# A change to a kernel

A Trainium2 kernel in raw Bass. Each change is traced through the code before it is run; then its result is given, and at the end why.

## The inputs

The reference program's inputs, by name, type and shape:

~~~text
x: float32 [15625, 64]
src: int32 [250000]
dst: int32 [250000]
edge_weight: float32 [250000]
L1_gnn_W_self1: float32 [64, 64]
L1_gnn_W_neigh1: float32 [64, 64]
L1_gnn_b1: float32 [64]
L1_gnn_W_self2: float32 [64, 64]
L1_gnn_W_neigh2: float32 [64, 64]
L1_gnn_b2: float32 [64]
~~~

## The kernel

This version passes the check below. Parts that the changes do not touch are left out, as marked.

~~~python
from contextlib import ExitStack
import numpy as np
import concourse.bass as bass
from concourse import mybir
F32 = mybir.dt.float32
I32 = mybir.dt.int32
U16 = mybir.dt.uint16
BF16 = mybir.dt.bfloat16
ALU = mybir.AluOpType
ACT = mybir.ActivationFunctionType
AX = mybir.AxisListType
P = 128
N, D, E = 15625, 64, 250000
LIGHT, SAGE = 3, 2
LAYERS = LIGHT + SAGE
EPS = 1e-5
SB = 2
BN = SB * P
NB = -(-N // BN)
G = NB * SB
WHOLE = N // P
NPAD = G * P
ROWS = -(-E // P)
FULL = E // P
LAST = E - FULL * P
CH = 16
BODY = 2 * CH
ITEMS = -(-(ROWS + NB - 1) // BODY) * BODY
RCH = -(-ROWS // CH)
SETS = -(-ITEMS // P)
SLOTS = SETS * P
RING = P
SEMS = 2 * CH
HOTS = 8
LOOKAHEAD = 4
BANKS = 4
COUNT_P, COUNT_F = 125, E // 125
DVE_COUNTS = 33
TABLES_AT = 5
BUFS = 4
NOWHERE = 1 << 20
DB = 4
STEPS = G // DB
Q = 4
PART = [0, 32, 64, 96, G]
assert RCH % 2 == 1 and STEPS % 2 == 1 and ROWS % SEMS == 2 and RING >= NB + 4 * CH
XNODES = 3
TOTAL = 2
def build_program(nc, x, src, dst, edge_weight, w_self1, w_neigh1, b1, w_self2, w_neigh2, b2, out):
    table = [x] + [nc.dram_tensor(f"table{l}", (NPAD, D), F32, kind="Internal").ap() for l in range(1, LAYERS)]
    table_p = [None] + [t.rearrange("(p g) d -> p g d", p=P) for t in table[1:]]
    edges = nc.dram_tensor("edges", (SLOTS, 2 * P), I32, kind="Internal").ap()
    edges_a = edges.rearrange("r (a e) -> r a e", a=2)
    by_block = nc.dram_tensor("by_block", (3 * E, 1), I32, kind="Internal").ap()
    by_block_a = by_block.rearrange("(a e) o -> a (e o)", a=3)
    ctx = ExitStack()
    with ctx:
        def sb(name, shape, dt=F32):
            return ctx.enter_context(nc.sbuf_tensor(name, shape, dt))
        def ps(name, shape, dt=F32):
            return ctx.enter_context(nc.psum_tensor(name, shape, dt))
        def sem(name):
            return ctx.enter_context(nc.semaphore(name))
        nodes = sb("nodes", [P, 4, G, D])
# ... lines 65 to 69 left out
        edge_c = sb("edge_c", [P, 2, CH, 2])
        msg = sb("msg", [P, RING, D + 1])
        hot = sb("hot", [P, HOTS, BN])
        ident = sb("ident", [P, P])
        ones = sb("ones", [P, P])
        zero = sb("zero", [P, 1])
        weights = sb("weights", [P, 2, D])
        bias = sb("bias", [1, 2, DB, D])
        count = sb("count", [P, NB + 1])
        edge_at = sb("edge_at", [P, NB + 1])
        edge_i = sb("edge_i", [P, NB + 1], I32)
        row_i = sb("row_i", [P, NB + 1], I32)
        row_at = sb("row_at", [P, NB + 1])
# ... lines 83 to 100 left out
        row_of = sb("row_of", [P, SETS], I32)
        held_i = sb("held_i", [P, SETS], I32)
        regs_f = sb("regs_f", [P, 3, SETS])
        pick = sb("pick", [P, BUFS], I32)
        rstd = sb("rstd", [P, G])
        sum_f = sb("sum_f", [P, G])
        rdeg = sb("rdeg", [P, G])
        both = sb("both", [P, 2, DB, 2 * D])
        bothT = sb("bothT", [P, 2, DB * P])
        rows = both[:, :, :, :].rearrange("p h g d -> p (h g d)").bitcast(I32).rearrange(
            "p (h a e) -> p h a e", h=BUFS, a=2)
        rowf = bothT[:, 0, :].rearrange("p (h e) -> p h e", h=BUFS)
        iota_i = bothT[:, 1, 0:BN].bitcast(I32)
        regs_i = bothT[0:3 * SETS, 1, BN:BN + P // 2].bitcast(U16)
        room = nodes[:, 1, :, :].rearrange("p g d -> p (g d)")
        dst_i = room[0:COUNT_P, 0:COUNT_F].bitcast(I32)
        dst_f = room[0:COUNT_P, COUNT_F:2 * COUNT_F]
        at = 2 * COUNT_F
        below = room[0:COUNT_P, at:at + COUNT_F // 2].bitcast(BF16)
        signs = room[0:COUNT_P, at + COUNT_F // 2:at + COUNT_F].bitcast(BF16)
# ... lines 121 to 132 left out
        before = hot[:, 0, 0:P]
# ... lines 134 to 143 left out
        sums = [ps(f"sums{i}", [P, 512]) for i in range(BANKS)]
        stage = [ps(f"stage{i}", [P, 512]) for i in range(3)]
        x_in, dst_in, par_in, tail_in, edges_out, src_in = (
            sem(n) for n in ("x_in", "dst_in", "par_in", "tail_in", "edges_out", "src_in"))
# ... lines 148 to 164 left out
        layer_in = sem("layer_in")
# ... lines 166 to 169 left out
        hot_ready = sem("hot_ready")
        items_done = sem("items_done")
        bank_free = sem("bank_free")
        deg_added, summed = sem("deg_added"), sem("summed")
        paced = sem("paced")
        centred, squared, var_set, std_set, normed = (sem(n) for n in ("centred", "squared", "var_set", "std_set", "normed"))
        mean_ready, node_ready, catT_ready = sem("mean_ready"), sem("node_ready"), sem("catT_ready")
        cat_T = sem("cat_T")
        dense_done, dense_out = sem("dense_done"), sem("dense_out")
        out_done = sem("out_done")
        block = ctx.enter_context(nc.Block())
        def steps(eng, body):
            with eng.Fori(0, STEPS // 2) as two:
                body(two * 2, 0)
                body(two * 2 + 1, 1)
            body(STEPS - 1, 0)
        def if_unsorted(eng):
            eng.wait_ge(order_known, 1)
            return eng.If(eng.value_load(unsorted_i[0:1, 0:1], min_val=0, max_val=E) > 0)
        def each_row(eng, body):
            with eng.Fori(0, FULL) as r:
                body(r, P)
            body(FULL, LAST)
        @block.sync
        def _(sp):
# ... lines 195 to 197 left out
            def load_src_rows(list_, signal):
                into = src_rows.rearrange("p (k e) -> p k e", k=SETS)
                r0 = (SETS - 1) * P
                sp.dma_start(into[:, 0:SETS - 1, :], list_[0:r0 * P].rearrange("(k p e) -> p k e", p=P, e=P)).then_inc(signal, 16)
                sp.dma_start(into[0:FULL - r0, SETS - 1, :], list_[r0 * P:FULL * P].rearrange("(r e) -> r e", e=P)).then_inc(signal, 16)
                sp.dma_start(into[FULL - r0:FULL - r0 + 1, SETS - 1, 0:LAST],
                             list_[FULL * P:E].rearrange("(r e) -> r e", r=1)).then_inc(signal, 16)
# ... lines 205 to 214 left out
            with if_unsorted(sp):
                def load(r, n):
                    for a, arr in enumerate((src, dst, edge_weight.bitcast(I32))):
                        sp.wait_ge(row_sorted, r + 1)
                        at = bass.ds(r * P, n)
                        sp.dma_start(edge_e[0:n, a:a + 1], arr[at].rearrange("(p o) -> p o", o=1)).then_inc(edge_in, 16)
                each_row(sp, load)
                sp.wait_ge(row_sorted, ROWS + 1)
# ... lines 223 to 228 left out
                sp.wait_ge(resorted, 16 * 7)
            sp.wait_ge(src_T, SETS // 4)
            sp.wait_ge(pads_set, 2)
            sp.dma_start(nodes[:, XNODES, 0:WHOLE, :], x[0:WHOLE * P, :].rearrange("(g p) d -> p g d", p=P)).then_inc(x_in, 16)
            sp.dma_start(nodes[0:N - WHOLE * P, XNODES, WHOLE, :], x[WHOLE * P:N, :]).then_inc(x_in, 16)
            for l, (ws, wn, b) in enumerate(((w_self1, w_neigh1, b1), (w_self2, w_neigh2, b2))):
                sp.dma_start(weights[0:D, l, :], ws).then_inc(par_in, 16)
                sp.dma_start(weights[D:2 * D, l, :], wn).then_inc(par_in, 16)
                for g in range(DB):
                    sp.dma_start(bias[:, l, g, :], b.rearrange("(r d) -> r d", r=1)).then_inc(par_in, 16)
            def relay(layer):
                def row(j, use):
                    sp.wait_ge(landed[j], use * 16)
                    sp.sem_inc(rows_landed, 1)
                uses = [len(range(j, ROWS, SEMS)) for j in range(SEMS)]
                with sp.Fori(0, ROWS // SEMS) as turn:
                    for j in range(SEMS):
                        row(j, turn + (layer * uses[j] + 1))
                for j in range(ROWS % SEMS):
                    row(j, (layer + 1) * uses[j])
            for l in range(LAYERS):
                relay(l)
                for q in range(Q):
                    if l == LIGHT - 1:
                        sp.wait_ge(normed, q + 1)
                        sp.dma_start(table_p[LIGHT][:, PART[q]:PART[q + 1], :],
                                     nodes[:, TOTAL, PART[q]:PART[q + 1], :]).then_inc(layer_in, 16)
                    if l == LIGHT:
                        sp.wait_ge(dense_out, 2 + PART[q + 1] // DB)
                        sp.dma_start(table_p[LIGHT + 1][:, PART[q]:PART[q + 1], :],
                                     nodes[:, XNODES, PART[q]:PART[q + 1], :]).then_inc(layer_in, 16)
                    if l == LIGHT + 1:
                        sp.wait_ge(normed, Q + q + 1)
                        g0, g1 = PART[q], min(PART[q + 1], WHOLE)
                        sp.dma_start(out[g0 * P:g1 * P, :].rearrange("(g p) d -> p g d", p=P),
                                     nodes[:, TOTAL, g0:g1, :]).then_inc(out_done, 16)
            sp.dma_start(out[WHOLE * P:N, :], nodes[0:N - WHOLE * P, TOTAL, WHOLE, :]).then_inc(out_done, 16)
            sp.wait_ge(out_done, 16 * (Q + 1))
            sp.wait_ge(layer_in, 16 * Q * (LAYERS - 1))
        @block.gpsimd
        def _(pool):
            pool.memset(src_rows[:, (SETS - 1) * P:SLOTS], 0).then_inc(pads_set, 1)
            for a, fill in enumerate((NOWHERE, 0)):
                pool.memset(tail[:, a, :], fill).then_inc(tail_set, 1)
            pool.memset(nodes[:, XNODES, WHOLE:G, :], 0.0).then_inc(pads_set, 1)
            pool.iota(iota_i, [[1, BN]], base=0, channel_multiplier=0).then_inc(iota_set, 1)
            pool.memset(ident[:, :], 0.0).then_inc(ident_set, 1)
            pool.wait_ge(ident_set, 1)
# ... lines 277 to 286 left out
                def scatter(r, n):
                    pool.wait_ge(placed, r + 1)
                    pool.sem_inc(paced, 1)
                    for a in range(3):
                        pool.indirect_dma_start(by_block, bass.IndirectOffsetOnAxis(place_i[0:n, a:a + 1], axis=0),
                                                edge_e[0:n, a:a + 1], None).then_inc(scattered[a], 16)
                    for a in range(3):
                        pool.wait_ge(scattered[a], r * 16 + 16)
                    pool.sem_inc(row_sorted, 1)
                each_row(pool, scatter)
                pool.wait_ge(resorted, 16 * 7)
            def gather_chunk(layer, c, q, first):
                pool.wait_ge(idx_ready, c + (layer * RCH + 1))
                if not first:
                    pool.wait_ge(items_done, c * CH + (layer * ITEMS + CH - RING + NB + HOTS))
                    pool.sem_inc(paced, 1)
                for j in range(CH if not isinstance(c, int) else min(CH, ROWS - c * CH)):
                    pool.indirect_dma_start(msg[:, q * CH + j, 0:D], None, table[layer],
                                            bass.IndirectOffsetOnAxis(index[:, q % 2, j:j + 1], axis=0)
                                            ).then_inc(landed[q % 2 * CH + j], 16)
            per = RING // CH
            for l in range(LAYERS):
# ... lines 309 to 312 left out
                if l == 0:
                    pool.wait_ge(edges_out, 48)
                    pool.wait_ge(rows_set, 1)
                    with pool.Fori(0, SETS // BUFS) as some:
                        for h in range(BUFS):
                            pool.wait_ge(tab_done, some * BUFS + (h + 1))
                            pool.tensor_copy(pick[:, h:h + 1], row_of[:, bass.ds(some * BUFS + h, 1)]).then_inc(picked, 1)
                            pool.wait_ge(picked, some * BUFS + (h + 1))
                            pool.sem_inc(paced, 1)
                            pool.indirect_dma_start(rows[:, h, :, :].rearrange("p a e -> p (a e)"), None, edges,
                                                    bass.IndirectOffsetOnAxis(pick[:, h:h + 1], axis=0)).then_inc(rows_in[h], 16)
                    for q in range(TABLES_AT, per):
                        gather_chunk(l, q, q, True)
                with pool.Fori(1, RCH // per) as turn:
                    for q in range(per):
                        gather_chunk(l, turn * per + q, q, False)
                for c in range(RCH // per * per, RCH):
                    gather_chunk(l, c, c % per, False)
                if l >= LIGHT:
                    src_of = TOTAL if l == LIGHT else XNODES
                    def copy(n, h):
                        pool.wait_ge(cat_T, n + ((l - LIGHT) * STEPS + 1))
                        pool.tensor_copy(both[:, h, :, 0:D], nodes[:, src_of, bass.ds(n * DB, DB), :]).then_inc(node_ready, 1)
                    steps(pool, copy)
        @block.tensor
        def _(pe):
            pe.wait_ge(falls_set, 1)
            nc.tensor.matmul(stage[2][:, 0:2], ones[:, :], falls[:, :], start=True, stop=True).then_inc(falls_sum, 1)
            with if_unsorted(pe):
                pe.wait_ge(sort_count, 1)
                nc.tensor.matmul(stage[0][:, 0:NB + 1], ones[:, :], count[:, :], start=True, stop=True).then_inc(ranked, 1)
                pe.wait_ge(before_set, 2)
                def rank_edges(r, n):
                    pe.wait_ge(inside_set, r + 1)
                    nc.tensor.matmul(stage[0][0:n, 0:NB], before[0:n, 0:n], inside[0:n, :], start=True, stop=True)
                    nc.tensor.matmul(stage[1][:, 0:NB], ones[0:n, :], inside[0:n, :], start=True, stop=True).then_inc(ranked, 1)
                each_row(pe, rank_edges)
            pe.wait_ge(ident_set, 2)
            for four in range(2 * SETS // 4):
                if four % (SETS // 4) == 0:
                    pe.wait_ge(src_done, 1 + four // (SETS // 4))
                rows_f = src_f if four < SETS // 4 else high.bitcast(F32)
                if four >= 2:
# ... lines 356 to 361 left out
            nc.tensor.matmul(stage[2][:, 0:NB + 1], ones[:, :], count[:, :], start=True, stop=True).then_inc(edge_sum, 1)
            pe.wait_ge(regs_ready, 1)
            nc.tensor.transpose(stage[2][0:3 * SETS, 0:P], regs_f[:, :, :].rearrange("p a k -> p (a k)"), ident[:, :]).then_inc(regs_T, 1)
            with pe.Fori(0, SETS // BUFS) as some:
                for h in range(BUFS):
                    pe.wait_ge(row_done, some * BUFS + (h + 1))
                    pe.wait_ge(tab_done, some * BUFS + (h + 1))
                    nc.tensor.transpose(sums[h][:, 0:P], rowf[:, h, :], ident[:, :])
                    nc.tensor.transpose(sums[h][:, P:2 * P], rows[:, h, 1, :].bitcast(F32), ident[:, :]).then_inc(row_T, 1)
            pe.wait_ge(regs_in, 48)
            flat = msg[:, :, :].rearrange("p r d -> p (r d)")
            def slots(at):
                return nc.values_load_multi_w_load_instructions(
                    item_regs[1:2, bass.ds(at, CH)], engines=[mybir.EngineType.PE], min_val=0, max_val=(RING - 1) * (D + 1),
                    skip_runtime_bounds_check_because="a slot is a row's low bits")[1]
            def rows_needed(at):
                return nc.values_load_multi_w_load_instructions(
                    item_regs[2:3, bass.ds(at + 3, CH // 4, 4)], engines=[mybir.EngineType.PE], min_val=1, max_val=ROWS)[1]
            def sum_layer(layer, width):
                with pe.Fori(0, ITEMS // BODY) as turn:
                    i = turn * BODY + layer * ITEMS
                    for h in range(2):
                        at = slots(turn * BODY + h * CH)
                        need = rows_needed(turn * BODY + h * CH)
                        for jj in range(CH):
                            j = h * CH + jj
                            if j % 4 == 0:
                                pe.wait_ge(rows_landed, need[jj // 4] + layer * ROWS)
                            if j % 2 == 0:
                                pe.wait_ge(bank_free, i + (j + 2))
                                pe.wait_ge(hot_ready, i + (j + 2))
                            for g in range(SB):
                                mm = nc.tensor.matmul(sums[j % BANKS][:, g * width:(g + 1) * width],
                                                      hot[:, j % HOTS, g * P:(g + 1) * P],
                                                      flat[:, bass.ds(at[jj], width)], start=True, stop=True)
                            mm.then_inc(items_done, 1)
            def dense(l):
                def turn_over(n, h):
                    t = n + l * STEPS
                    pe.wait_ge(mean_ready, t + 1)
                    pe.wait_ge(node_ready, t + 1)
                    pe.wait_ge(catT_ready, t + 1)
                    for g in range(DB):
                        tr = nc.tensor.transpose(stage[h][:, g * P:(g + 1) * P], both[:, h, g, :], ident[:, :])
                    tr.then_inc(cat_T, 1)
                def product(n, h):
                    t = n + l * STEPS
                    pe.wait_ge(catT_ready, t + 3)
                    pe.wait_ge(dense_out, t + 1)
                    nc.tensor.matmul(sums[h][:, 0:DB * D], ones[0:1, :], bias[:, l, :, :].rearrange("p g d -> p (g d)"),
                                     start=True, stop=False)
                    if l == 1:
                        nc.tensor.matmul(sums[h][:, 0:DB * D], ident[:, :],
                                         nodes[:, TOTAL, bass.ds(n * DB, DB), :].rearrange("p g d -> p (g d)"),
                                         start=False, stop=False)
                    for g in range(DB):
                        mm = nc.tensor.matmul(sums[h][:, g * D:(g + 1) * D], bothT[:, h, g * P:(g + 1) * P], weights[:, l, :],
                                              start=False, stop=g == DB - 1)
                    mm.then_inc(dense_done, 1)
                turn_over(0, 0)
                with pe.Fori(0, STEPS // 2) as two:
                    turn_over(two * 2 + 1, 1)
                    product(two * 2, 0)
                    turn_over(two * 2 + 2, 0)
                    product(two * 2 + 1, 1)
                product(STEPS - 1, 0)
            with pe.Fori(0, LIGHT) as l:
                sum_layer(l, D)
            sum_layer(LIGHT, D + 1)
            pe.wait_ge(par_in, 16 * 2 * (2 + DB))
            dense(0)
            sum_layer(LIGHT + 1, D)
            dense(1)
        @block.scalar
        def _(act):
            def node_row(n):
                return nodes[:, n, :, :].rearrange("p g d -> p (g d)")
            def clear(n):
                nc.scalar.activation(node_row(n), zero[:, 0:1].to_broadcast([P, G * D]), ACT.Copy).then_inc(cleared, 1)
            def src_columns(n):
                to = (src_x if n < SETS // 4 else src_t[:, :])
                c = n % (SETS // 4) * 512
                act.wait_ge(src_T, n + 1)
                nc.scalar.activation(to[:, c:c + 512], stage[n % 2][:, :], ACT.Copy).then_inc(src_tab, 1)
            def index_chunk(layer, c, h):
                act.wait_ge(rows_landed, c * CH + (layer * ROWS - CH + 1))
                nc.scalar.activation(index[:, h, :], (src_t[:, :] if layer else src_x)[:, bass.ds(c * CH, CH)],
                                     ACT.Copy).then_inc(idx_ready, 1)
            def index_chunks(layer, c0, c1):
                with act.Fori(c0 // 2, c1 // 2) as two:
                    index_chunk(layer, two * 2 + 1, 1)
                    index_chunk(layer, two * 2 + 2, 0)
# ... lines 454 to 477 left out
            for n in range(3):
                act.dma_start(item_regs[n:n + 1, :].rearrange("r (k p) -> r k p", k=SETS),
                              regs_i[n * SETS:(n + 1) * SETS, :]).then_inc(regs_in, 16)
            with act.Fori(0, SETS // BUFS) as some:
                for h in range(BUFS):
                    act.wait_ge(row_T, some * BUFS + (h + 1))
                    nc.scalar.activation(edge_t[:, bass.ds((some * BUFS + h) * P, P), :].rearrange("p c a -> p a c"),
                                         sums[h][:, 0:2 * P].rearrange("p (a c) -> p a c", a=2), ACT.Copy).then_inc(tab_done, 1)
            for c in range(early, RING // CH + 1):
                index_chunk(0, c, c % 2)
            def norm(n, squares, scale):
                for q in range(Q):
                    gs = slice(PART[q], PART[q + 1])
                    act.wait_ge(centred, n * Q + q + 1)
                    nc.scalar.activation(nodes[:, squares, gs, :], nodes[:, TOTAL, gs, :], ACT.Square).then_inc(squared, 1)
                for q in range(Q):
                    gs = slice(PART[q], PART[q + 1])
                    act.wait_ge(var_set, n * Q + q + 1)
                    nc.scalar.activation(rstd[:, gs], rstd[:, gs], ACT.Sqrt, scale=scale).then_inc(std_set, 1)
            def dense(l, to, func):
                def columns(n, h):
                    t = n + l * STEPS
                    act.wait_ge(cat_T, t + 3)
                    nc.scalar.activation(bothT[:, h, :], stage[h][:, :], ACT.Copy).then_inc(catT_ready, 1)
                def result(n, h):
                    act.wait_ge(dense_done, n + (l * STEPS + 1))
                    nc.scalar.activation(nodes[:, to, bass.ds(n * DB, DB), :],
                                         sums[h][:, 0:DB * D].rearrange("p (g d) -> p g d", g=DB), func).then_inc(dense_out, 1)
                columns(0, 0)
                with act.Fori(0, STEPS // 2) as two:
                    columns(two * 2 + 1, 1)
                    result(two * 2, 0)
                    columns(two * 2 + 2, 0)
                    result(two * 2 + 1, 1)
                result(STEPS - 1, 0)
            for l in range(LAYERS):
                if l:
                    act.wait_ge(rows_landed, l * ROWS)
                    nc.scalar.activation(index[:, 0, :], src_t[:, 0:CH], ACT.Copy).then_inc(idx_ready, 1)
                index_chunks(l, 0 if l else RING // CH, RCH)
                if l == 0:
                    act.wait_ge(tab_done, BUFS + SETS)
                    act.wait_ge(idx_ready, RCH)
                    clear(1)
                if l in (1, 2):
                    act.wait_ge(summed, l)
                    clear(l - 1)
                if l < LIGHT - 1:
                    for q in range(Q):
                        if q < Q - 1:
                            upto = act.value_load(item_at_i[0:1, PART[q + 1] // SB:PART[q + 1] // SB + 1], min_val=0, max_val=ITEMS)
                            act.wait_ge(bank_free, upto + (l * ITEMS + BANKS))
                        else:
                            act.wait_ge(bank_free, (l + 1) * ITEMS + BANKS)
                        act.dma_start(table_p[l + 1][:, PART[q]:PART[q + 1], :],
                                      nodes[:, l, PART[q]:PART[q + 1], :]).then_inc(layer_in, 16)
                if l == LIGHT - 1:
                    norm(0, XNODES, float((LIGHT + 1) ** 2))
                if l == LIGHT:
                    dense(0, XNODES, ACT.Relu)
                if l == LIGHT + 1:
                    dense(1, TOTAL, ACT.Copy)
                    norm(1, 0, 1.0)
        @block.vector
        def _(dve):
            chained = [0]
            def link(ins):
                chained[0] += 1
                ins.then_inc(dve_chain, 1)
                dve.wait_ge(dve_chain, chained[0])
            nc.vector.memset(ones[:, :], 1.0)
            nc.vector.memset(zero[:, :], 0.0)
            nc.vector.memset(degree[:, :], 0.0)
            nc.vector.memset(zeros_b[:, :], 0.0)
            nc.vector.memset(item_at[:, 0:1], 0.0)
            nc.vector.memset(msg[:, :, D:D + 1], 1.0)
            link(nc.vector.memset(count[:, :], 0.0))
            link(nc.vector.memset(count[0:COUNT_P, NB:NB + 1], float(COUNT_F)))
            dve.sem_inc(items_done, HOTS)
            dve.sem_inc(bank_free, BANKS)
            dve.sem_inc(tab_done, BUFS)
            for ready in (cat_T, catT_ready, dense_out):
                dve.sem_inc(ready, 2)
            link(nc.vector.memset(falls[:, :], 0.0))
            dve.wait_ge(dst_in, 16)
            link(nc.vector.tensor_copy(dst_f, dst_i))
            dve.sem_inc(starts_set, 1)
            link(nc.vector.tensor_tensor(below[:, 0:COUNT_F - 1], dst_f[:, 0:COUNT_F - 1], dst_f[:, 1:COUNT_F], ALU.is_gt))
# ... lines 566 to 577 left out
                def step(ins, base=None):
                    sorted_[0] += 1
                    ins.then_inc(sort_chain, 1)
                    dve.wait_ge(sort_chain, sorted_[0] if base is None else base + sorted_[0])
# ... lines 582 to 671 left out
            def columns(layer, at, chunk, h):
                nc.vector.tensor_copy(edge_c[:, h, :, :], edge_t[:, bass.ds(at, CH), :]).then_inc(cols_in, 1)
                dve.wait_ge(cols_in, chunk + (layer * (ITEMS // CH) + 1))
            def one_hot(j):
                c = edge_c[:, j // CH % 2, j % CH, :]
                nc.vector.tensor_scalar(hot[:, j % HOTS, :], iota_p[:, :], c[:, 0:1], c[:, 1:2],
                                        ALU.is_equal, ALU.mult).then_inc(hot_ready, 1)
            def add_layer(layer, to, degrees):
                width = D + 1 if degrees else D
                def body(turn, last):
                    i = turn * BODY + layer * ITEMS
                    for h in range(2):
                        groups = nc.values_load_multi_w_load_instructions(
                            item_regs[0:1, bass.ds(turn * BODY + h * CH, CH)], engines=[mybir.EngineType.DVE],
                            min_val=0, max_val=G - SB,
                            skip_runtime_bounds_check_because="a block's first group is below G by construction")[1]
                        for jj in range(CH):
                            j = h * CH + jj
                            ahead = j + LOOKAHEAD
                            if not (last and ahead >= BODY):
                                if ahead % CH == 0:
                                    columns(layer, turn * BODY + ahead, turn * 2 + ahead // CH, ahead // CH % 2)
                                if j % 2 == 0:
                                    dve.wait_ge(items_done, i + (ahead + 2))
                                one_hot(ahead)
                            if j % 2 == 0:
                                dve.wait_ge(items_done, i + (HOTS + j + 2))
                            dve.wait_ge(bank_free, i + (BANKS + j))
                            got = sums[j % BANKS][:, 0:SB * width].rearrange("p (g d) -> p g d", g=SB)
                            if degrees:
                                d = degree[:, bass.ds(groups[jj], SB)]
                                nc.vector.tensor_tensor(d, d, got[:, :, D], ALU.add).then_inc(deg_added, 1)
                            s = (nodes[:, to, bass.ds(groups[jj], SB), :] if isinstance(to, int) else
                                 nodes[:, bass.ds(to, 1), bass.ds(groups[jj], SB), :].rearrange("p l g d -> p (l g) d"))
                            nc.vector.tensor_tensor(s, s, got[:, :, 0:D], ALU.add).then_inc(bank_free, 1)
                columns(layer, 0, 0, 0)
                for k in range(LOOKAHEAD):
                    one_hot(k)
                with dve.Fori(0, ITEMS // BODY - 1) as turn:
                    body(turn, False)
                body(ITEMS // BODY - 1, True)
                dve.wait_ge(bank_free, (layer + 1) * ITEMS + BANKS)
            with dve.Fori(0, LIGHT - 1) as l:
                dve.wait_ge(cleared, l + 1)
                add_layer(l, l, False)
                nc.vector.tensor_tensor(nodes[:, TOTAL, :, :], nodes[:, TOTAL, :, :],
                                        nodes[:, bass.ds(l, 1), :, :].rearrange("p l g d -> p (l g) d"), ALU.add).then_inc(summed, 1)
                dve.wait_ge(summed, l + 1)
            add_layer(LIGHT - 1, TOTAL, False)
            def norm(n):
                def wide(v, q):
                    return v.unsqueeze(2).to_broadcast([P, PART[q + 1] - PART[q], D])
                for q in range(Q):
                    gs = slice(PART[q], PART[q + 1])
                    if n == 1:
                        dve.wait_ge(dense_out, 2 + STEPS + PART[q + 1] // DB)
                    link(nc.vector.tensor_reduce(sum_f[:, gs], nodes[:, TOTAL, gs, :], AX.X, ALU.add))
                    link(nc.vector.tensor_scalar(stage[2][:, gs], sum_f[:, gs], 1.0 / D, None, ALU.mult))
                    nc.vector.tensor_tensor(nodes[:, TOTAL, gs, :], nodes[:, TOTAL, gs, :], wide(stage[2][:, gs], q),
                                            ALU.subtract).then_inc(centred, 1)
                for q in range(Q):
                    gs = slice(PART[q], PART[q + 1])
                    dve.wait_ge(squared, n * Q + q + 1)
                    link(nc.vector.tensor_reduce(sum_f[:, gs], nodes[:, XNODES if n == 0 else 0, gs, :], AX.X, ALU.add))
                    nc.vector.tensor_scalar(rstd[:, gs], sum_f[:, gs], 1.0 / (D * (LIGHT + 1) ** 2) if n == 0 else 1.0 / D, EPS,
                                            ALU.mult, ALU.add).then_inc(var_set, 1)
                for q in range(Q):
                    gs = slice(PART[q], PART[q + 1])
                    dve.wait_ge(std_set, n * Q + q + 1)
                    link(nc.vector.reciprocal(stage[2][:, gs], rstd[:, gs]))
                    nc.vector.tensor_tensor(nodes[:, TOTAL, gs, :], nodes[:, TOTAL, gs, :], wide(stage[2][:, gs], q),
                                            ALU.mult).then_inc(normed, 1)
            norm(0)
            link(nc.vector.memset(edge_t[:, :, 1], 1.0))
            dve.wait_ge(cleared, 3)
            add_layer(LIGHT, 0, True)
            dve.wait_ge(deg_added, ITEMS)
            link(nc.vector.tensor_scalar(rdeg[:, :], degree[:, :], 1.0, None, ALU.max))
            link(nc.vector.reciprocal(rdeg[:, :], rdeg[:, :]))
            link(nc.vector.tensor_copy(stage[2][:, 0:G], rdeg[:, :]))
            def means(l, half):
                def step(n, h):
                    dve.wait_ge(cat_T, n + (l * STEPS + 1))
                    gs = bass.ds(n * DB, DB)
                    nc.vector.tensor_tensor(both[:, h, :, D:2 * D], nodes[:, half, gs, :],
                                            stage[2][:, gs].unsqueeze(2).to_broadcast([P, DB, D]), ALU.mult).then_inc(mean_ready, 1)
                steps(dve, step)
            means(0, 0)
            dve.wait_ge(cleared, 4)
            add_layer(LIGHT + 1, 1, False)
            means(1, 1)
            norm(1)
ARGS = ["x", "src", "dst", "edge_weight", "L1_gnn_W_self1", "L1_gnn_W_neigh1", "L1_gnn_b1",
        "L1_gnn_W_self2", "L1_gnn_W_neigh2", "L1_gnn_b2"]
def kernel(**inputs):
    import concourse.bacc as bacc
    from concourse.bass_utils import run_bass_kernel_spmd
    nc = bacc.Bacc("TRN2", target_bir_lowering=False, num_devices=1)
    arrays, args = {}, []
    for name in ARGS:
        a = np.ascontiguousarray(inputs[name])
        arrays[f"in_{name}"] = a
        args.append(nc.dram_tensor(f"in_{name}", a.shape, mybir.dt.from_np(a.dtype), kind="ExternalInput").ap())
    args.append(nc.dram_tensor("out", (N, D), F32, kind="ExternalOutput").ap())
# ... lines 776 to 779 left out
~~~

## The check

Each version is built for the chip and then run in the instruction-level simulator with its race detector on. The run must end, and the outputs must be finite and agree with the reference within bounds. A version can fail by a data race, a semaphore race, a deadlock, NaN or inf, wrong values, a read of memory that it has not written, or a refusal by the build. The simulator fills memory that was never written with NaN and refuses most reads of bytes that still belong to an earlier tile. The race detector takes semaphore waits and drains, with what follows from them, as order. Queue order serves between TensorE's matmuls and transposes, except in the row-tile case below; on another engine it does not order a compute instruction's write after an earlier compute instruction's read, whatever the distance. It also counts as data races, when nothing orders them, two engines on one PSUM bank and 32-partition quadrant, reads included; two matmuls from different row tiles of one tiling mode into one bank and quadrant; and two Pool instructions in which different Q7 cores both read or both write the same 16 partitions, the cores being counted from each operand's start partition. A wait on an engine's compute instruction covers its earlier compute instructions. Most reads of SBUF or PSUM bytes last written under another tensor's name are refused, padding included.

## Change 1, to the kernel above

~~~diff
--- before.py
+++ after.py
@@ -42,7 +42,9 @@
 DB = 4
 STEPS = G // DB
 Q = 4
+LEAD = 6
 PART = [0, 32, 64, 96, G]
+assert ITEMS // BODY == 2 * STEPS + 1 and RCH == 4 * (STEPS - 2) + LEAD + 1
 assert RCH % 2 == 1 and STEPS % 2 == 1 and ROWS % SEMS == 2 and RING >= NB + 4 * CH
 XNODES = 3
 TOTAL = 2
@@ -73,7 +75,7 @@
         ident = sb("ident", [P, P])
         ones = sb("ones", [P, P])
         zero = sb("zero", [P, 1])
-        weights = sb("weights", [P, 2, D])
+        weights = sb("weights", [P, 2, 2, 2 * D])
         bias = sb("bias", [1, 2, DB, D])
         count = sb("count", [P, NB + 1])
         edge_at = sb("edge_at", [P, NB + 1])
@@ -104,14 +106,14 @@
         pick = sb("pick", [P, BUFS], I32)
         rstd = sb("rstd", [P, G])
         sum_f = sb("sum_f", [P, G])
-        rdeg = sb("rdeg", [P, G])
-        both = sb("both", [P, 2, DB, 2 * D])
-        bothT = sb("bothT", [P, 2, DB * P])
-        rows = both[:, :, :, :].rearrange("p h g d -> p (h g d)").bitcast(I32).rearrange(
-            "p (h a e) -> p h a e", h=BUFS, a=2)
-        rowf = bothT[:, 0, :].rearrange("p (h e) -> p h e", h=BUFS)
-        iota_i = bothT[:, 1, 0:BN].bitcast(I32)
-        regs_i = bothT[0:3 * SETS, 1, BN:BN + P // 2].bitcast(U16)
+        rdeg = rstd
+        mean = sb("mean", [P, 2, DB * D])
+        own = sb("own", [P, DB * D])
+        turned = sb("turned", [P, 2, DB * P])
+        rows = hot[:, 4:8, :].bitcast(I32).rearrange("p h (a e) -> p h a e", a=2)
+        rowf = turned[:, 0, :].rearrange("p (h e) -> p h e", h=BUFS)
+        iota_i = turned[:, 1, 0:BN].bitcast(I32)
+        regs_i = turned[0:3 * SETS, 1, BN:BN + P // 2].bitcast(U16)
         room = nodes[:, 1, :, :].rearrange("p g d -> p (g d)")
         dst_i = room[0:COUNT_P, 0:COUNT_F].bitcast(I32)
         dst_f = room[0:COUNT_P, COUNT_F:2 * COUNT_F]
@@ -173,9 +175,11 @@
         deg_added, summed = sem("deg_added"), sem("summed")
         paced = sem("paced")
         centred, squared, var_set, std_set, normed = (sem(n) for n in ("centred", "squared", "var_set", "std_set", "normed"))
-        mean_ready, node_ready, catT_ready = sem("mean_ready"), sem("node_ready"), sem("catT_ready")
-        cat_T = sem("cat_T")
-        dense_done, dense_out = sem("dense_done"), sem("dense_out")
+        own_ready, self_turned, self_copied, self_done, self_out = (
+            sem(n) for n in ("own_ready", "self_turned", "self_copied", "self_done", "self_out"))
+        degrees_known, weights_clear = sem("degrees_known"), sem("weights_clear")
+        mean_ready, mean_turned, mean_copied = sem("mean_ready"), sem("mean_turned"), sem("mean_copied")
+        dense_done, dense_out, hidden_ready = sem("dense_done"), sem("dense_out"), sem("hidden_ready")
         out_done = sem("out_done")
         block = ctx.enter_context(nc.Block())
         def steps(eng, body):
@@ -232,8 +236,10 @@
             sp.dma_start(nodes[:, XNODES, 0:WHOLE, :], x[0:WHOLE * P, :].rearrange("(g p) d -> p g d", p=P)).then_inc(x_in, 16)
             sp.dma_start(nodes[0:N - WHOLE * P, XNODES, WHOLE, :], x[WHOLE * P:N, :]).then_inc(x_in, 16)
             for l, (ws, wn, b) in enumerate(((w_self1, w_neigh1, b1), (w_self2, w_neigh2, b2))):
-                sp.dma_start(weights[0:D, l, :], ws).then_inc(par_in, 16)
-                sp.dma_start(weights[D:2 * D, l, :], wn).then_inc(par_in, 16)
+                sp.wait_ge(weights_clear, 1)
+                for at in (0, D):
+                    sp.dma_start(weights[at:at + D, l, 0, at:at + D], ws).then_inc(par_in, 16)
+                    sp.dma_start(weights[at:at + D, l, 1, at:at + D], wn).then_inc(par_in, 16)
                 for g in range(DB):
                     sp.dma_start(bias[:, l, g, :], b.rearrange("(r d) -> r d", r=1)).then_inc(par_in, 16)
             def relay(layer):
@@ -254,7 +260,7 @@
                         sp.dma_start(table_p[LIGHT][:, PART[q]:PART[q + 1], :],
                                      nodes[:, TOTAL, PART[q]:PART[q + 1], :]).then_inc(layer_in, 16)
                     if l == LIGHT:
-                        sp.wait_ge(dense_out, 2 + PART[q + 1] // DB)
+                        sp.wait_ge(hidden_ready, PART[q + 1] // DB)
                         sp.dma_start(table_p[LIGHT + 1][:, PART[q]:PART[q + 1], :],
                                      nodes[:, XNODES, PART[q]:PART[q + 1], :]).then_inc(layer_in, 16)
                     if l == LIGHT + 1:
@@ -329,11 +335,16 @@
                 for c in range(RCH // per * per, RCH):
                     gather_chunk(l, c, c % per, False)
                 if l >= LIGHT:
-                    src_of = TOTAL if l == LIGHT else XNODES
-                    def copy(n, h):
-                        pool.wait_ge(cat_T, n + ((l - LIGHT) * STEPS + 1))
-                        pool.tensor_copy(both[:, h, :, 0:D], nodes[:, src_of, bass.ds(n * DB, DB), :]).then_inc(node_ready, 1)
-                    steps(pool, copy)
+                    half = l - LIGHT
+                    if half == 0:
+                        pool.wait_ge(degrees_known, 1)
+                    pool.wait_ge(bank_free, (l + 1) * ITEMS + BANKS)
+                    def means(n, h):
+                        pool.wait_ge(mean_turned, n + (half * STEPS + 1))
+                        gs = bass.ds(n * DB, DB)
+                        pool.tensor_tensor(mean[:, h, :].rearrange("p (g d) -> p g d", g=DB), nodes[:, half, gs, :],
+                                           rdeg[:, gs].unsqueeze(2).to_broadcast([P, DB, D]), ALU.mult).then_inc(mean_ready, 1)
+                    steps(pool, means)
         @block.tensor
         def _(pe):
             pe.wait_ge(falls_set, 1)
@@ -377,8 +388,8 @@
             def rows_needed(at):
                 return nc.values_load_multi_w_load_instructions(
                     item_regs[2:3, bass.ds(at + 3, CH // 4, 4)], engines=[mybir.EngineType.PE], min_val=1, max_val=ROWS)[1]
-            def sum_layer(layer, width):
-                with pe.Fori(0, ITEMS // BODY) as turn:
+            def sum_items(layer, width, first, last):
+                with pe.Fori(first, last) as turn:
                     i = turn * BODY + layer * ITEMS
                     for h in range(2):
                         at = slots(turn * BODY + h * CH)
@@ -395,28 +406,49 @@
                                                       hot[:, j % HOTS, g * P:(g + 1) * P],
                                                       flat[:, bass.ds(at[jj], width)], start=True, stop=True)
                             mm.then_inc(items_done, 1)
+            def turn_self(l, n):
+                pe.wait_ge(own_ready, n + (l * STEPS + 1))
+                for two in range(DB // 2):
+                    tr = nc.tensor.transpose(stage[0][:, two * P:(two + 1) * P], own[:, two * P:(two + 1) * P], ident[:, :])
+                tr.then_inc(self_turned, 1)
+            def product_self(l, n):
+                pe.wait_ge(self_copied, n + (l * STEPS + 1))
+                pe.wait_ge(self_out, n + (l * STEPS + 1))
+                nc.tensor.matmul(stage[2][:, 0:DB * D], ones[0:1, :], bias[:, l, :, :].rearrange("p g d -> p (g d)"),
+                                 start=True, stop=False)
+                if l == 1:
+                    nc.tensor.matmul(stage[2][:, 0:DB * D], ident[:, :],
+                                     nodes[:, TOTAL, bass.ds(n * DB, DB), :].rearrange("p g d -> p (g d)"),
+                                     start=False, stop=False)
+                for two in range(DB // 2):
+                    mm = nc.tensor.matmul(stage[2][:, two * P:(two + 1) * P], turned[:, 0, two * P:(two + 1) * P],
+                                          weights[:, l, 0, :], start=False, stop=two == DB // 2 - 1)
+                mm.then_inc(self_done, 1)
+            def sage_layer(l, width):
+                layer = LIGHT + l
+                turn_self(l, 0)
+                with pe.Fori(0, STEPS - 1) as n:
+                    sum_items(layer, width, n * 2, n * 2 + 2)
+                    product_self(l, n)
+                    turn_self(l, n + 1)
+                sum_items(layer, width, 2 * STEPS - 2, 2 * STEPS)
+                product_self(l, STEPS - 1)
+                sum_items(layer, width, 2 * STEPS, ITEMS // BODY)
             def dense(l):
                 def turn_over(n, h):
                     t = n + l * STEPS
                     pe.wait_ge(mean_ready, t + 1)
-                    pe.wait_ge(node_ready, t + 1)
-                    pe.wait_ge(catT_ready, t + 1)
-                    for g in range(DB):
-                        tr = nc.tensor.transpose(stage[h][:, g * P:(g + 1) * P], both[:, h, g, :], ident[:, :])
-                    tr.then_inc(cat_T, 1)
+                    pe.wait_ge(mean_copied, t + 1)
+                    for two in range(DB // 2):
+                        tr = nc.tensor.transpose(stage[h][:, two * P:(two + 1) * P], mean[:, h, two * P:(two + 1) * P], ident[:, :])
+                    tr.then_inc(mean_turned, 1)
                 def product(n, h):
                     t = n + l * STEPS
-                    pe.wait_ge(catT_ready, t + 3)
+                    pe.wait_ge(mean_copied, t + 3)
                     pe.wait_ge(dense_out, t + 1)
-                    nc.tensor.matmul(sums[h][:, 0:DB * D], ones[0:1, :], bias[:, l, :, :].rearrange("p g d -> p (g d)"),
-                                     start=True, stop=False)
-                    if l == 1:
-                        nc.tensor.matmul(sums[h][:, 0:DB * D], ident[:, :],
-                                         nodes[:, TOTAL, bass.ds(n * DB, DB), :].rearrange("p g d -> p (g d)"),
-                                         start=False, stop=False)
-                    for g in range(DB):
-                        mm = nc.tensor.matmul(sums[h][:, g * D:(g + 1) * D], bothT[:, h, g * P:(g + 1) * P], weights[:, l, :],
-                                              start=False, stop=g == DB - 1)
+                    for two in range(DB // 2):
+                        mm = nc.tensor.matmul(sums[h][:, two * P:(two + 1) * P], turned[:, h, two * P:(two + 1) * P],
+                                              weights[:, l, 1, :], start=True, stop=True)
                     mm.then_inc(dense_done, 1)
                 turn_over(0, 0)
                 with pe.Fori(0, STEPS // 2) as two:
@@ -426,11 +458,13 @@
                     product(two * 2 + 1, 1)
                 product(STEPS - 1, 0)
             with pe.Fori(0, LIGHT) as l:
-                sum_layer(l, D)
-            sum_layer(LIGHT, D + 1)
-            pe.wait_ge(par_in, 16 * 2 * (2 + DB))
+                sum_items(l, D, 0, ITEMS // BODY)
+            pe.wait_ge(par_in, 16 * 2 * (4 + DB))
+            pe.wait_ge(normed, Q)
+            sage_layer(0, D + 1)
             dense(0)
-            sum_layer(LIGHT + 1, D)
+            pe.wait_ge(hidden_ready, STEPS)
+            sage_layer(1, D)
             dense(1)
         @block.scalar
         def _(act):
@@ -494,15 +528,44 @@
                     gs = slice(PART[q], PART[q + 1])
                     act.wait_ge(var_set, n * Q + q + 1)
                     nc.scalar.activation(rstd[:, gs], rstd[:, gs], ACT.Sqrt, scale=scale).then_inc(std_set, 1)
-            def dense(l, to, func):
+            def take_own(l, n):
+                if not isinstance(n, int) or n:
+                    act.wait_ge(self_turned, n + l * STEPS)
+                nc.scalar.activation(own[:, :].rearrange("p (g d) -> p g d", g=DB),
+                                     nodes[:, XNODES if l else TOTAL, bass.ds(n * DB, DB), :], ACT.Copy).then_inc(own_ready, 1)
+            def copy_self(l, n):
+                act.wait_ge(self_turned, n + (l * STEPS + 1))
+                nc.scalar.activation(turned[:, 0, 0:DB // 2 * P], stage[0][:, 0:DB // 2 * P], ACT.Copy).then_inc(self_copied, 1)
+            def keep_self(l, n):
+                act.wait_ge(self_done, n + (l * STEPS + 1))
+                nc.scalar.activation(nodes[:, XNODES, bass.ds(n * DB, DB), :],
+                                     stage[2][:, 0:DB * D].rearrange("p (g d) -> p g d", g=DB), ACT.Copy).then_inc(self_out, 1)
+            def sage_chunks(l):
+                layer = LIGHT + l
+                take_own(l, 0)
+                copy_self(l, 0)
+                take_own(l, 1)
+                index_chunks(layer, 0, LEAD)
+                with act.Fori(0, STEPS - 2) as n:
+                    keep_self(l, n)
+                    copy_self(l, n + 1)
+                    take_own(l, n + 2)
+                    for c in (LEAD + 1, LEAD + 3):
+                        index_chunk(layer, n * 4 + c, 1)
+                        index_chunk(layer, n * 4 + (c + 1), 0)
+                for n in (STEPS - 2, STEPS - 1):
+                    keep_self(l, n)
+                    if n + 1 < STEPS:
+                        copy_self(l, n + 1)
+            def dense(l):
                 def columns(n, h):
-                    t = n + l * STEPS
-                    act.wait_ge(cat_T, t + 3)
-                    nc.scalar.activation(bothT[:, h, :], stage[h][:, :], ACT.Copy).then_inc(catT_ready, 1)
+                    act.wait_ge(mean_turned, n + (l * STEPS + 3))
+                    nc.scalar.activation(turned[:, h, 0:DB // 2 * P], stage[h][:, 0:DB // 2 * P], ACT.Copy).then_inc(mean_copied, 1)
                 def result(n, h):
-                    act.wait_ge(dense_done, n + (l * STEPS + 1))
-                    nc.scalar.activation(nodes[:, to, bass.ds(n * DB, DB), :],
-                                         sums[h][:, 0:DB * D].rearrange("p (g d) -> p g d", g=DB), func).then_inc(dense_out, 1)
+                    if l == 0:
+                        act.wait_ge(dense_out, n + 3)
+                        gs = bass.ds(n * DB, DB)
+                        nc.scalar.activation(nodes[:, XNODES, gs, :], nodes[:, XNODES, gs, :], ACT.Relu).then_inc(hidden_ready, 1)
                 columns(0, 0)
                 with act.Fori(0, STEPS // 2) as two:
                     columns(two * 2 + 1, 1)
@@ -514,7 +577,14 @@
                 if l:
                     act.wait_ge(rows_landed, l * ROWS)
                     nc.scalar.activation(index[:, 0, :], src_t[:, 0:CH], ACT.Copy).then_inc(idx_ready, 1)
-                index_chunks(l, 0 if l else RING // CH, RCH)
+                if l == LIGHT + 1:
+                    act.wait_ge(layer_in, (LAYERS - 1) * Q * 16)
+                if l == LIGHT:
+                    act.wait_ge(normed, Q)
+                if l < LIGHT:
+                    index_chunks(l, 0 if l else RING // CH, RCH)
+                else:
+                    sage_chunks(l - LIGHT)
                 if l == 0:
                     act.wait_ge(tab_done, BUFS + SETS)
                     act.wait_ge(idx_ready, RCH)
@@ -534,9 +604,9 @@
                 if l == LIGHT - 1:
                     norm(0, XNODES, float((LIGHT + 1) ** 2))
                 if l == LIGHT:
-                    dense(0, XNODES, ACT.Relu)
+                    dense(0)
                 if l == LIGHT + 1:
-                    dense(1, TOTAL, ACT.Copy)
+                    dense(1)
                     norm(1, 0, 1.0)
         @block.vector
         def _(dve):
@@ -546,6 +616,7 @@
                 ins.then_inc(dve_chain, 1)
                 dve.wait_ge(dve_chain, chained[0])
             nc.vector.memset(ones[:, :], 1.0)
+            nc.vector.memset(weights[:, :, :, :], 0.0).then_inc(weights_clear, 1)
             nc.vector.memset(zero[:, :], 0.0)
             nc.vector.memset(degree[:, :], 0.0)
             nc.vector.memset(zeros_b[:, :], 0.0)
@@ -556,7 +627,8 @@
             dve.sem_inc(items_done, HOTS)
             dve.sem_inc(bank_free, BANKS)
             dve.sem_inc(tab_done, BUFS)
-            for ready in (cat_T, catT_ready, dense_out):
+            dve.sem_inc(self_out, 1)
+            for ready in (mean_turned, mean_copied, dense_out):
                 dve.sem_inc(ready, 2)
             link(nc.vector.memset(falls[:, :], 0.0))
             dve.wait_ge(dst_in, 16)
@@ -718,12 +790,24 @@
                                         nodes[:, bass.ds(l, 1), :, :].rearrange("p l g d -> p (l g) d"), ALU.add).then_inc(summed, 1)
                 dve.wait_ge(summed, l + 1)
             add_layer(LIGHT - 1, TOTAL, False)
+            def totals(l, first, last):
+                def total(n, h):
+                    dve.wait_ge(dense_done, n + (l * STEPS + 1))
+                    gs = bass.ds(n * DB, DB)
+                    nc.vector.tensor_tensor(nodes[:, TOTAL if l else XNODES, gs, :], nodes[:, XNODES, gs, :],
+                                            sums[h][:, 0:DB * D].rearrange("p (g d) -> p g d", g=DB), ALU.add).then_inc(dense_out, 1)
+                with dve.Fori(first // 2, last // 2) as two:
+                    total(two * 2, 0)
+                    total(two * 2 + 1, 1)
+                if last % 2:
+                    total(last - 1, 0)
             def norm(n):
                 def wide(v, q):
                     return v.unsqueeze(2).to_broadcast([P, PART[q + 1] - PART[q], D])
                 for q in range(Q):
                     gs = slice(PART[q], PART[q + 1])
                     if n == 1:
+                        totals(1, PART[q] // DB, PART[q + 1] // DB)
                         dve.wait_ge(dense_out, 2 + STEPS + PART[q + 1] // DB)
                     link(nc.vector.tensor_reduce(sum_f[:, gs], nodes[:, TOTAL, gs, :], AX.X, ALU.add))
                     link(nc.vector.tensor_scalar(stage[2][:, gs], sum_f[:, gs], 1.0 / D, None, ALU.mult))
@@ -747,19 +831,12 @@
             add_layer(LIGHT, 0, True)
             dve.wait_ge(deg_added, ITEMS)
             link(nc.vector.tensor_scalar(rdeg[:, :], degree[:, :], 1.0, None, ALU.max))
-            link(nc.vector.reciprocal(rdeg[:, :], rdeg[:, :]))
-            link(nc.vector.tensor_copy(stage[2][:, 0:G], rdeg[:, :]))
-            def means(l, half):
-                def step(n, h):
-                    dve.wait_ge(cat_T, n + (l * STEPS + 1))
-                    gs = bass.ds(n * DB, DB)
-                    nc.vector.tensor_tensor(both[:, h, :, D:2 * D], nodes[:, half, gs, :],
-                                            stage[2][:, gs].unsqueeze(2).to_broadcast([P, DB, D]), ALU.mult).then_inc(mean_ready, 1)
-                steps(dve, step)
-            means(0, 0)
+            nc.vector.reciprocal(rdeg[:, :], rdeg[:, :]).then_inc(degrees_known, 1)
+            dve.wait_ge(self_out, 1 + STEPS)
+            totals(0, 0, STEPS)
             dve.wait_ge(cleared, 4)
             add_layer(LIGHT + 1, 1, False)
-            means(1, 1)
+            dve.wait_ge(self_out, 1 + 2 * STEPS)
             norm(1)
 ARGS = ["x", "src", "dst", "edge_weight", "L1_gnn_W_self1", "L1_gnn_W_neigh1", "L1_gnn_b1",
         "L1_gnn_W_self2", "L1_gnn_W_neigh2", "L1_gnn_b2"]
~~~

### Trace

1. Hunks in order.
   - Constants: `LEAD = 6` and two new asserts.
   - `weights` becomes [P,2,2,128].
   - `rdeg = rstd`. `both` and `bothT` give way to `mean`, `own` and `turned`. `rows` moves into `hot[:, 4:8, :]`.
   - Semaphores `self_*`, `mean_turned`, `mean_copied`, `hidden_ready`, `degrees_known`, `weights_clear` and `own_ready` arrive.
   - Sync: block-diagonal weight loads; table 4 waits on `hidden_ready`.
   - Pool: the means move here.
   - PE: `sum_items`, `turn_self` and `product_self` on `stage[0]`/`stage[2]`; `dense` keeps only the mean half.
   - ACT: `take_own`, `copy_self`, `keep_self`, interleaved chunks, Relu in place.
   - DVE: memset of `weights`, presets, `totals`, `degrees_known`, `self_out` waits.

2. Constants. NB=62, G=124, STEPS=31, ROWS=1954, ITEMS=2016, RCH=123. ITEMS//BODY = 63 = 2·31+1, and 4·29+6+1 = 123, so both asserts hold. Space: −4096 (`both`) −496 (`rdeg`) +1536 (`weights`) +2048 (`mean`) +1024 (`own`) = +16 bytes per partition, which is small.

3. Weights. Does a DMA meet the memset? Sync has `sp.wait_ge(weights_clear, 1)` first, and the off-diagonal blocks stay zero. Per layer there are 4+4 DMAs, so the total is 2·8·16 = 256 = `16 * 2 * (4 + DB)`. A transpose of `own[:, two*P:...]` puts two groups' 64 features on 128 partitions, and the block-diagonal weight gives two groups of 64 outputs. Shapes and values agree.

4. `rows` in `hot`. The first `one_hot(4)` waits `items_done` 6, which the preset 8 already meets. Could PE still be reading `rows` then? `columns` reads `edge_t` inside `add_layer`, which has no `tab_done` wait. The order on ACT's `edge_t` writes must therefore stand before it, in lines left out. Any such order carries `row_T`, which follows PE's read of `rows`. Other `hot` aliases are partly left out and are not guessed at. The slots are fully overwritten by `one_hot`, under the same tensor name.

5. Index chunks. Sage layers make chunk 0, then `index_chunks(layer, 0, LEAD)` gives 1..6. Trip n gives 4n+7..4n+10; n=0 gives 7..10, n=28 gives 119..122. Odd chunks use half 1. Nothing is missed.

6. Can the ACT/PE interleave deadlock? Before `keep_self(n)` ACT has issued chunks to 4n+6. PE's `product_self(n)` follows items to 64n+63, which need at most row 64n+64, chunk 4n+3: issued. Chunk 4n+6 itself waits for row 16(4n+5)+1, whose gather needs, for n of 1 and more, 64n+30 items done (the preset 8 cancels HOTS).
   - n=0: chunk 5 lies ahead of the gathers with `first` False, which start at chunk 8, so its gather waits for no items.
   - n=15: 990 items lie inside 960..1023.
   - n=29: 1886 items lie inside 1856..1919.
   - PE enters those turns after `turn_self(n)`, which needs `own_ready` n+1, given one trip earlier.
   - At the tail, `product_self(30)` needs `self_copied` 31 and `self_out` 31 = 1+30. ACT gives `keep_self(29)` and `copy_self(30)`, then `keep_self(30)`.

   No cycle.

7. Single buffers.
   - `own`: `take_own(n)` waits `self_turned` n, so transpose n−1 has read it.
   - `stage[0]`: `turn_self(n+1)` follows `product_self(n)`, which waited `self_copied` n+1.
   - `turned[:, 0]`: `copy_self(n+1)` follows ACT's wait `self_done` n+1.
   - `stage[2]`: `product_self(n+1)` needs `self_out` n+2, which is the preset plus n+1 copies.
   - `keep_self(1, n)` overwrites the `XNODES` groups that `take_own` read. The path own_ready, transpose, self_copied, self_done orders that write after the read.

8. Bank conflicts on `stage[2]`. `norm(0)` uses it on DVE; PE waits `normed` 4 before `sage_layer(0)`. `norm(1)` uses it after `dve.wait_ge(self_out, 1 + 2 * STEPS)`. The old `rdeg` copy in that bank is gone. As the Trainium skill says of PSUM, two engines in one bank and quadrant collide at any address, but these phases are separated.

9. Pool's means. Operands `nodes`, `rdeg` and `mean` are SBUF, so the page's ban on GpSimd touching PSUM is respected. `mean` half h is reused when `mean_turned` n+1 holds: with preset 2, transposes to n−2 are done. At the layer seam, steps 30 and 31 both use half 0 and `mean_turned` 32 covers only transpose 29. `pool.wait_ge(bank_free, (l + 1) * ITEMS + BANKS)` covers the rest, since layer 4's items follow `dense(0)` on PE.

10. `sums` across phases. `dense(0)` writes `sums[0]` after `mean_ready`, which follows the complete `bank_free`. In layer 4 the first item's `bank_free` wait is met in advance by the preset. Is DVE's `total(30)` read of `sums[0]` finished? `pe.wait_ge(hidden_ready, STEPS)` follows ACT's wait `dense_out` 33 in `result(30)`. That closes it. Inside dense, `product` waits `dense_out` t+1, so total n−2 is finished. For t=31 the same `hidden_ready` wait serves.

11. `XNODES` and `TOTAL`. Squares in `XNODES` are read by DVE before `normed`, on which ACT waits. `totals(0)` waits `self_out` 32. Relu waits `dense_out` n+3. ACT's own Relu output is read by `take_own(1, 0)`; ACT queue order would not suffice. ACT waits `layer_in` 256, and Sync issued the last table after `hidden_ready` 31, so the read is ordered. The same wait frees `XNODES` from the table DMA. `totals(1)` writes `TOTAL` only after PE's residual matmuls, through `self_out` 63.

12. `rdeg` on `rstd`. The new `rdeg` follows the linked reciprocal of `norm(0)`. `norm(1)` writes `rstd` only after all four `totals` (groups of steps 0–8, 8–16, 16–24, 24–31). The last total waits `dense_done` 62, which needs `mean_ready` 62, so Pool's reads are over. `dense(1)` keeps moving because `totals` run inside the first loop of `norm(1)`, before any wait on `squared`.

13. Result values. Layer 0 is relu(self + bias + mean·W). Layer 1 is self + bias + residual + mean·W. Both match the previous sums. `start=True` on `stage[2]` comes only from the bias, so the later matmuls accumulate.

14. Weighing. `pe.Fori(first, last)` now takes bounds `n * 2` and `n * 2 + 2`; whether the builder accepts them is not settled by the printed lines. No fault was found. The riskiest access is layer 4's first write to `sums[0]`, closed by `pe.wait_ge(hidden_ready, STEPS)`. The forecast is a pass.

Verdict before the run: it passes the check (chance of passing: 77 in 100).

### Result

The version passed the check.

## Why change 1 passed

A near version failed with a data race:

~~~text
PsumBankConflict: PSUM bank conflict (core 0): PE WRITE(stage2) and the earlier PE WRITE(stage2) both use PSUM bank 7, partitions 0-31, and nothing orders them: the earlier instruction is PE instruction #12295 and engine PE is only synchronized with PE instructions through #12285. PSUM collision: two Tensor Engine matmuls from different row tiles (stationary operands at SBUF partitions 0 and 64, tiling mode 64x128) write the same PSUM bank quadrant (partitions 0-127 and 0-127) without ordering. The PE array runs different row tiles of one tiling mode concurrently; on trn2 this is NRT error 1004 (PSUM_COLLISION) at 4 or more fp32 columns per matmul and silently wrong sums at 1-2 columns.
[cut]
~~~

From that version to this one:

~~~diff
--- before.py
+++ after.py
@@ -76,5 +76,5 @@
         ones = sb("ones", [P, P])
         zero = sb("zero", [P, 1])
-        weights = sb("weights", [P, 2, 2, D])
+        weights = sb("weights", [P, 2, 2, 2 * D])
         bias = sb("bias", [1, 2, DB, D])
         count = sb("count", [P, NB + 1])
@@ -178,5 +178,5 @@
         own_ready, self_turned, self_copied, self_done, self_out = (
             sem(n) for n in ("own_ready", "self_turned", "self_copied", "self_done", "self_out"))
-        degrees_known = sem("degrees_known")
+        degrees_known, weights_clear = sem("degrees_known"), sem("weights_clear")
         mean_ready, mean_turned, mean_copied = sem("mean_ready"), sem("mean_turned"), sem("mean_copied")
         dense_done, dense_out, hidden_ready = sem("dense_done"), sem("dense_out"), sem("hidden_ready")
@@ -237,7 +237,8 @@
             sp.dma_start(nodes[0:N - WHOLE * P, XNODES, WHOLE, :], x[WHOLE * P:N, :]).then_inc(x_in, 16)
             for l, (ws, wn, b) in enumerate(((w_self1, w_neigh1, b1), (w_self2, w_neigh2, b2))):
-                for lower in (0, D):
-                    sp.dma_start(weights[lower:lower + D, l, 0, :], ws).then_inc(par_in, 16)
-                    sp.dma_start(weights[lower:lower + D, l, 1, :], wn).then_inc(par_in, 16)
+                sp.wait_ge(weights_clear, 1)
+                for at in (0, D):
+                    sp.dma_start(weights[at:at + D, l, 0, at:at + D], ws).then_inc(par_in, 16)
+                    sp.dma_start(weights[at:at + D, l, 1, at:at + D], wn).then_inc(par_in, 16)
                 for g in range(DB):
                     sp.dma_start(bias[:, l, g, :], b.rearrange("(r d) -> r d", r=1)).then_inc(par_in, 16)
@@ -406,8 +407,4 @@
                                                       flat[:, bass.ds(at[jj], width)], start=True, stop=True)
                             mm.then_inc(items_done, 1)
-            def columns_of(h, g):
-                return turned[g % 2 * D:(g % 2 + 1) * D, h, g // 2 * P:(g // 2 + 1) * P]
-            def weights_of(l, which, g):
-                return weights[g % 2 * D:(g % 2 + 1) * D, l, which, :]
             def turn_self(l, n):
                 pe.wait_ge(own_ready, n + (l * STEPS + 1))
@@ -424,7 +421,7 @@
                                      nodes[:, TOTAL, bass.ds(n * DB, DB), :].rearrange("p g d -> p (g d)"),
                                      start=False, stop=False)
-                for g in range(DB):
-                    mm = nc.tensor.matmul(stage[2][:, g * D:(g + 1) * D], columns_of(0, g), weights_of(l, 0, g),
-                                          start=False, stop=g == DB - 1)
+                for two in range(DB // 2):
+                    mm = nc.tensor.matmul(stage[2][:, two * P:(two + 1) * P], turned[:, 0, two * P:(two + 1) * P],
+                                          weights[:, l, 0, :], start=False, stop=two == DB // 2 - 1)
                 mm.then_inc(self_done, 1)
             def sage_layer(l, width):
@@ -450,7 +447,7 @@
                     pe.wait_ge(mean_copied, t + 3)
                     pe.wait_ge(dense_out, t + 1)
-                    for g in range(DB):
-                        mm = nc.tensor.matmul(sums[h][:, g * D:(g + 1) * D], columns_of(h, g), weights_of(l, 1, g),
-                                              start=True, stop=True)
+                    for two in range(DB // 2):
+                        mm = nc.tensor.matmul(sums[h][:, two * P:(two + 1) * P], turned[:, h, two * P:(two + 1) * P],
+                                              weights[:, l, 1, :], start=True, stop=True)
                     mm.then_inc(dense_done, 1)
                 turn_over(0, 0)
@@ -620,4 +617,5 @@
                 dve.wait_ge(dve_chain, chained[0])
             nc.vector.memset(ones[:, :], 1.0)
+            nc.vector.memset(weights[:, :, :, :], 0.0).then_inc(weights_clear, 1)
             nc.vector.memset(zero[:, :], 0.0)
             nc.vector.memset(degree[:, :], 0.0)
~~~

The easiest place to break is the pair-wise product into one bank. `turned` holds two groups' 64 features on partitions 0-63 and 64-127. The near version multiplied each half alone: `turned[g % 2 * D:(g % 2 + 1) * D, h, ...]`, with even and odd g writing neighbouring columns of one `stage[2]`. The message names that: stationary operands at partitions 0 and 64, mode 64x128, both PE writes to `stage2` in bank 7. The pair is likely adjacent g in `product_self`.

The rule comes from the message and the check: queue order does not serve across row tiles of one tiling mode that write one PSUM bank and quadrant. The Trainium skill's PSUM page agrees and reports error 1004 at 4 or more fp32 columns; these matmuls wrote 64. The near version's `sums[h]` products had the same form; no report on them is shown.

This version contracts all 128 partitions: `turned[:, 0, two * P:(two + 1) * P]` against `weights[:, l, 0, :]`, and likewise in `dense`, so no product sits in a lower row tile. The block-diagonal loads `weights[at:at + D, l, 0, at:at + D]` keep the two groups apart. The off-diagonal zeros come from the memset, and `sp.wait_ge(weights_clear, 1)` orders the DMAs after it.

On a chip. No chip run of this version is shown, and a pass in the simulator leaves that open.

The trace in hindsight. The forecast was right, but the risk shown by the near version was never raised. Step 3 found the full-height block-diagonal product and checked it for values only; step 8 looked for collisions on `stage[2]` between two engines, not between row tiles of PE.

Step 13 is false as written: "`start=True` on `stage[2]` comes only from the bias". The `falls` and `count` matmuls into `stage[2]` also have `start=True`; in the sage phase only the bias has it there.

Step 1 counts two new asserts, and step 2 says both hold; the diff adds one assert that joins two conditions, and both conditions hold. The other counts hold on recounting: 63 turns, 123 chunks, 16 bytes, `par_in` 256, `layer_in` 256, `self_out` 63.

Step 4 rests on left-out lines and infers an order it does not show. The pass settles step 14's doubt: the builder accepts `pe.Fori(first, last)` with `n * 2` bounds.

To carry over. When a change packs two 64-feature groups onto 128 partitions for TensorE, check the start partitions of the stationary operands writing one PSUM bank: halves at 0 and 64 are different row tiles, which queue order does not order, while a full 128-partition contraction with block-diagonal weights avoids them.
